# Reordering of the rotary-query steps within the attention pipeline on the Scalar and Vector engines

A Trainium2 kernel in raw Bass, reviewed for correctness before it was run.

## The reference

~~~python
import numpy as np
import jax
import jax.numpy as jnp
def _softmax(x, axis=-1):
    return jax.nn.softmax(x, axis=axis)
def _gelu(x):
    return jax.nn.gelu(x, approximate=True)
def _silu(x):
    return jax.nn.silu(x)
def _sigmoid(x):
    return jax.nn.sigmoid(x)
def _layernorm(x, axis=-1, eps=1e-05):
    m = jnp.mean(x, axis=axis, keepdims=True)
    v = jnp.var(x, axis=axis, keepdims=True)
    return (x - m) / jnp.sqrt(v + eps)
def _scatter_add(tgt, idx, src, axis=0):
    return tgt.at[idx].add(src)
def _segment_sum(src, seg, n):
    return jax.ops.segment_sum(src, seg, n)
kernel_name = 'mk_seq_preln_d1_jaxref_r8_d210f3'
def setup_inputs(seed: int=0):
    np.random.seed(seed)
    _w = jnp.asarray
    def _L0_attn_setup():
        import jax, jax.numpy as jnp
        import numpy as np
        B, S, HID = (2, 256, 256)
        NH, DN, DR, DV, RANK = (16, 128, 64, 128, 64)
        DQK = DN + DR
        SCALE = DQK ** (-0.5)
        EPS = 1e-05
        def _rope(x, theta):
            x1, x2 = (x[..., 0::2], x[..., 1::2])
            c, s = (jnp.cos(theta), jnp.sin(theta))
            return jnp.stack([x1 * c - x2 * s, x1 * s + x2 * c], axis=-1).reshape(x.shape)
        def _layernorm(x, gamma, beta):
            mu = jnp.mean(x, axis=-1, keepdims=True)
            var = jnp.var(x, axis=-1, keepdims=True)
            return (x - mu) * jax.lax.rsqrt(var + EPS) * gamma + beta
        key = jax.random.key(seed)
        ks = jax.random.split(key, 8)
        def xavier(k, fan_in, fan_out, gain=1.0):
            lim = gain * np.sqrt(6.0 / (fan_in + fan_out))
            return jax.random.uniform(k, (fan_in, fan_out), jnp.float32, -lim, lim)
        return {'hidden_states': jax.random.normal(ks[0], (B, S, HID), jnp.float32), 'freqs_cis': jax.random.uniform(ks[1], (S, DR // 2), jnp.float32) * 2.0 * np.pi, 'Wq': xavier(ks[2], HID, NH * DQK), 'Wkv_a': xavier(ks[3], HID, RANK + DR), 'kv_gamma': jnp.ones((RANK,), jnp.float32), 'kv_beta': jnp.zeros((RANK,), jnp.float32), 'Wkv_b': xavier(ks[4], RANK, NH * (DN + DV)), 'Wout': xavier(ks[5], NH * DV, HID, gain=1.0 / np.sqrt(2.0))}
    _L0_attn_in = _L0_attn_setup()
    def _L0_ffn_setup():
        import jax, jax.numpy as jnp
        import numpy as np
        B, S, D = (4, 64, 256)
        E, K, H = (8, 2, 176)
        HS = 2 * 176
        ALPHA = 0.001
        W_SCALE = 0.02
        def _moe_forward(hidden_states, gate_w, w_gate, w_up, w_down, sw_gate, sw_up, sw_down):
            b, s, d = hidden_states.shape
            x = hidden_states.reshape(-1, d)
            T = x.shape[0]
            logits = x @ gate_w
            scores = jax.nn.softmax(logits, axis=-1)
            topk_w, topk_idx = jax.lax.top_k(scores, K)
            mask = jax.nn.one_hot(topk_idx, E, dtype=scores.dtype).sum(axis=1)
            ce = mask.mean(axis=0)
            Pi = scores.mean(axis=0)
            aux_loss = (Pi * ce * E).sum() * ALPHA
            comb = jnp.zeros((T, E), dtype=x.dtype)
            comb = comb.at[jnp.arange(T)[:, None], topk_idx].add(topk_w)
            g = jax.nn.silu(jnp.einsum('td,edh->teh', x, w_gate)) * jnp.einsum('td,edh->teh', x, w_up)
            routed = jnp.einsum('teh,ehd,te->td', g, w_down, comb)
            shared = jax.nn.silu(x @ sw_gate) * (x @ sw_up) @ sw_down
            out = (routed + shared).reshape(b, s, d)
            return (out, aux_loss)
        key = jax.random.key(seed)
        ks = jax.random.split(key, 8)
        rn = lambda k, sh: jax.random.normal(k, sh, dtype=jnp.float32)
        return {'hidden_states': rn(ks[0], (B, S, D)), 'gate_w': rn(ks[1], (D, E)) * W_SCALE, 'w_gate': rn(ks[2], (E, D, H)) * W_SCALE, 'w_up': rn(ks[3], (E, D, H)) * W_SCALE, 'w_down': rn(ks[4], (E, H, D)) * W_SCALE, 'sw_gate': rn(ks[5], (D, HS)) * W_SCALE, 'sw_up': rn(ks[6], (D, HS)) * W_SCALE, 'sw_down': rn(ks[7], (HS, D)) * W_SCALE}
    _L0_ffn_in = _L0_ffn_setup()
    _d = {'L0_attn_hidden_states': _L0_attn_in['hidden_states'], 'L0_attn_freqs_cis': _L0_attn_in['freqs_cis'], 'L0_attn_Wq': _L0_attn_in['Wq'], 'L0_attn_Wkv_a': _L0_attn_in['Wkv_a'], 'L0_attn_kv_gamma': _L0_attn_in['kv_gamma'], 'L0_attn_kv_beta': _L0_attn_in['kv_beta'], 'L0_attn_Wkv_b': _L0_attn_in['Wkv_b'], 'L0_attn_Wout': _L0_attn_in['Wout'], 'L0_ffn_gate_w': _L0_ffn_in['gate_w'], 'L0_ffn_w_gate': _L0_ffn_in['w_gate'], 'L0_ffn_w_up': _L0_ffn_in['w_up'], 'L0_ffn_w_down': _L0_ffn_in['w_down'], 'L0_ffn_sw_gate': _L0_ffn_in['sw_gate'], 'L0_ffn_sw_up': _L0_ffn_in['sw_up'], 'L0_ffn_sw_down': _L0_ffn_in['sw_down']}
    _x0 = _d['L0_attn_hidden_states']
    _d['L0_attn_hidden_states'] = jax.random.normal(jax.random.fold_in(jax.random.key(seed), 1), (8, 256, 256), dtype=_x0.dtype)
    del _x0
    return _d
def reference(L0_attn_hidden_states, L0_attn_freqs_cis, L0_attn_Wq, L0_attn_Wkv_a, L0_attn_kv_gamma, L0_attn_kv_beta, L0_attn_Wkv_b, L0_attn_Wout, L0_ffn_gate_w, L0_ffn_w_gate, L0_ffn_w_up, L0_ffn_w_down, L0_ffn_sw_gate, L0_ffn_sw_up, L0_ffn_sw_down):
    def _L0_attn_ref(hidden_states, freqs_cis, Wq, Wkv_a, kv_gamma, kv_beta, Wkv_b, Wout):
        import jax, jax.numpy as jnp
        import numpy as np
        B, S, HID = (2, 256, 256)
        NH, DN, DR, DV, RANK = (16, 128, 64, 128, 64)
        DQK = DN + DR
        SCALE = DQK ** (-0.5)
        EPS = 1e-05
        def _rope(x, theta):
            x1, x2 = (x[..., 0::2], x[..., 1::2])
            c, s = (jnp.cos(theta), jnp.sin(theta))
            return jnp.stack([x1 * c - x2 * s, x1 * s + x2 * c], axis=-1).reshape(x.shape)
        def _layernorm(x, gamma, beta):
            mu = jnp.mean(x, axis=-1, keepdims=True)
            var = jnp.var(x, axis=-1, keepdims=True)
            return (x - mu) * jax.lax.rsqrt(var + EPS) * gamma + beta
        b, s, _ = hidden_states.shape
        max_len = freqs_cis.shape[0]
        pos = jnp.arange(s) % max_len
        theta = freqs_cis[pos]
        q = (hidden_states @ Wq).reshape(b, s, NH, DQK)
        q_nope, q_rope = (q[..., :DN], q[..., DN:])
        q_rope = _rope(q_rope, theta[None, :, None, :])
        kv = hidden_states @ Wkv_a
        kv_c, k_rope = (kv[..., :RANK], kv[..., RANK:])
        k_rope = _rope(k_rope, theta[None, :, :])
        kv_c = _layernorm(kv_c, kv_gamma, kv_beta)
        kvb = (kv_c @ Wkv_b).reshape(b, s, NH, DN + DV)
        k_nope, v = (kvb[..., :DN], kvb[..., DN:])
        k = jnp.concatenate([k_nope, jnp.broadcast_to(k_rope[:, :, None, :], (b, s, NH, DR))], axis=-1)
        q = jnp.concatenate([q_nope, q_rope], axis=-1)
        scores = jnp.einsum('bthd,bshd->btsh', q, k) * SCALE
        weights = jax.nn.softmax(scores.astype(jnp.float32), axis=2).astype(q.dtype)
        attn = jnp.einsum('btsh,bshd->bthd', weights, v).reshape(b, s, NH * DV)
        return attn @ Wout
    def _L0_ffn_ref(hidden_states, gate_w, w_gate, w_up, w_down, sw_gate, sw_up, sw_down):
        import jax, jax.numpy as jnp
        import numpy as np
        B, S, D = (4, 64, 256)
        E, K, H = (8, 2, 176)
        HS = 2 * 176
        ALPHA = 0.001
        W_SCALE = 0.02
        def _moe_forward(hidden_states, gate_w, w_gate, w_up, w_down, sw_gate, sw_up, sw_down):
            b, s, d = hidden_states.shape
            x = hidden_states.reshape(-1, d)
            T = x.shape[0]
            logits = x @ gate_w
            scores = jax.nn.softmax(logits, axis=-1)
            topk_w, topk_idx = jax.lax.top_k(scores, K)
            mask = jax.nn.one_hot(topk_idx, E, dtype=scores.dtype).sum(axis=1)
            ce = mask.mean(axis=0)
            Pi = scores.mean(axis=0)
            aux_loss = (Pi * ce * E).sum() * ALPHA
            comb = jnp.zeros((T, E), dtype=x.dtype)
            comb = comb.at[jnp.arange(T)[:, None], topk_idx].add(topk_w)
            g = jax.nn.silu(jnp.einsum('td,edh->teh', x, w_gate)) * jnp.einsum('td,edh->teh', x, w_up)
            routed = jnp.einsum('teh,ehd,te->td', g, w_down, comb)
            shared = jax.nn.silu(x @ sw_gate) * (x @ sw_up) @ sw_down
            out = (routed + shared).reshape(b, s, d)
            return (out, aux_loss)
        out, _aux = _moe_forward(hidden_states, gate_w, w_gate, w_up, w_down, sw_gate, sw_up, sw_down)
        return out
    x = L0_attn_hidden_states
    x = x + _L0_attn_ref(_layernorm(x, axis=-1), L0_attn_freqs_cis, L0_attn_Wq, L0_attn_Wkv_a, L0_attn_kv_gamma, L0_attn_kv_beta, L0_attn_Wkv_b, L0_attn_Wout)
    x = x + _L0_ffn_ref(_layernorm(x, axis=-1), L0_ffn_gate_w, L0_ffn_w_gate, L0_ffn_w_up, L0_ffn_w_down, L0_ffn_sw_gate, L0_ffn_sw_up, L0_ffn_sw_down)
    return x
_drawn_inputs = setup_inputs
def setup_inputs(seed=0):
    import zlib
    import numpy as np
    out = dict(_drawn_inputs(seed))
    spreads = {'L0_attn_kv_gamma': (1.0, 0.6), 'L0_attn_kv_beta': (0.0, 0.415)}
    factors = {'L0_attn_freqs_cis': 8.0,
     'L0_attn_Wq': 8.0,
     'L0_attn_Wkv_a': 4.793,
     'L0_ffn_gate_w': 8.0,
     'L0_ffn_w_gate': 8.0,
     'L0_ffn_w_up': 8.0,
     'L0_ffn_w_down': 8.0,
     'L0_ffn_sw_gate': 2.881,
     'L0_ffn_sw_up': 2.851,
     'L0_ffn_sw_down': 2.845}
    for name, (base, spread) in spreads.items():
        noise = np.random.default_rng([zlib.crc32(name.encode()), seed]).standard_normal(out[name].shape)
        drawn = base * np.exp(spread * noise) if base else spread * noise
        out[name] = jnp.asarray(drawn.astype(out[name].dtype))
    for name, factor in factors.items():
        out[name] = (out[name] * factor).astype(out[name].dtype)
    return out
~~~

## The kernel before

This version passed the check below.

Parts that the change does not touch are left out, as marked.

~~~python
from contextlib import ExitStack
import concourse.bass as bass
from concourse import mybir
F32 = mybir.dt.float32
F32R = mybir.dt.float32r
ALU = mybir.AluOpType
ACT = mybir.ActivationFunctionType
AX = mybir.AxisListType
P = 128
B, S, D = 8, 256, 256
NT = S // P
KD = D // P
NH, DN, DR, DV, RANK = 16, 128, 64, 128, 64
DQK = DN + DR
NP = NH // 2
HR = DR // 2
E, H = 8, 176
EH = E * H
HS = 2 * H
ER = EH // P
ES = -(-HS // P)
CH = ES + ER
LO = 32
CK = LO + E
TOP = 2
SCALE = float(DQK) ** -0.5
EPS = 1e-5
STAGE = 6
WO = 4
TW = 2 * P + 3 * RANK
# ... lines 31 to 42 left out
class AllEvents:
    def __init__(self, nc, ctx):
        def count(name, per_round, head=0):
            return Events(ctx.enter_context(nc.semaphore(name)), per_round, head)
# ... lines 47 to 62 left out
        self.swap_done = count("swap_done", NP)
        self.qhi_done = count("qhi_done", NP)
        self.ohi_done = count("ohi_done", NP)
        self.exp_done = count("exp_done", NH)
# ... lines 67 to 73 left out
        self.qcos_done = count("qcos_done", NP)
        self.qlo_done = count("qlo_done", NP)
        self.olo_done = count("olo_done", NP, head=1)
        self.max_done = count("max_done", NH)
# ... lines 78 to 109 left out
        self.latent_zero = ctx.enter_context(nc.semaphore("latent_zero"))
        self.ones_set = ctx.enter_context(nc.semaphore("ones_set"))
class Layer:
    def __init__(self, nc, ctx):
        def sb(name, shape, dt=F32):
            return ctx.enter_context(nc.sbuf_tensor(name, shape, dt))
        def bank(name):
            return ctx.enter_context(nc.psum_tensor(name, [P, 2, S], F32))
# ... lines 118 to 142 left out
def weights(nc, L, d):
    with ExitStack() as ctx:
        def sb(name, shape, dt=F32):
            return ctx.enter_context(nc.sbuf_tensor(name, shape, dt))
        def sem(name):
            return ctx.enter_context(nc.semaphore(name))
# ... lines 149 to 361 left out
def loop(nc, L, d):
    ev = L.events
    with ExitStack() as ctx:
        def sb(name, shape, dt=F32):
            return ctx.enter_context(nc.sbuf_tensor(name, shape, dt))
# ... lines 367 to 432 left out
        def _(pe):
# ... lines 434 to 462 left out
            def scores(i, h):
                p, n = divmod(h, 2)
                pe.wait_ge(ev.qlo_done.sem, ev.qlo_done.upto(i, p + 1))
                if h == 0:
                    pe.wait_ge(ev.klo_done.sem, ev.klo_done.upto(i, 1))
# ... lines 468 to 479 left out
                elif h == 1:
                    pe.wait_ge(ev.kn_done.sem, ev.kn_done.upto(i, 1))
                else:
                    pe.wait_ge(ev.plo_done.sem, ev.plo_done.upto(i, h - 1))
                for c in range(NT):
                    for j in range(NT):
                        last = nc.tensor.transpose(L.ps_t[h % 2][:, c, tile(j)], probs[h % 3][:, j, tile(c)], L.ident[:, :])
                last.then_inc(ev.t_full.sem, 1)
            def attend(i, h):
                p, n = divmod(h, 2)
                pe.wait_ge(ev.plo_done.sem, ev.plo_done.upto(i, h + 1))
                if n == 0:
                    pe.wait_ge(ev.olo_done.sem, ev.olo_done.upto(i, p))
                if h == 0:
                    pe.wait_ge(ev.kvlo_done.sem, ev.kvlo_done.upto(i, 1))
                twice = "p n c -> p (n c)"
                last = three(L.ps_o[:, n, :],
                             [(kv_hi[:, c, :, :].rearrange(twice), kv_lo[:, c, :, :].rearrange(twice),
                               pT_hi[h % 3][:, c, :], pT_lo[h % 3][:, c, :]) for c in range(NT)])
                last.then_inc(ev.pv_done.sem, 1)
            def project(i, p):
                pe.wait_ge(ev.olo_done.sem, ev.olo_done.upto(i, p + 1))
                if p == 0:
                    pe.wait_ge(ev.osb_done.sem, ev.osb_done.before(i, 1))
                for j in range(NT):
                    last = three(L.ps_y[:, j, :], [(o_hi[p % 2][:, tile(j)], o_lo[p % 2][:, tile(j)], L.wo_hi[:, p, :], L.wo_lo[:, p, :])],
                                 start=p == 0 and j == 0, stop=p == NP - 1, skip=True)
                last.then_inc(ev.out_done.sem, 1)
            def attention(i):
                pe.wait_ge(ev.xalo_done.sem, ev.xalo_done.upto(i, 1))
                query(i, 0)
                query(i, 1)
                for p in range(NP + 4):
                    if p < NP:
                        scores(i, 2 * p)
                    if 3 <= p < NP + 3:
                        project(i, p - 3)
                    if 1 <= p < NP + 1:
                        turn(i, 2 * p - 2)
                    if 2 <= p < NP + 2:
                        attend(i, 2 * p - 4)
                        attend(i, 2 * p - 3)
                    if p < NP:
                        scores(i, 2 * p + 1)
                    if p + 2 < NP:
                        query(i, p + 2)
                    if 1 <= p < NP + 1:
                        turn(i, 2 * p - 1)
            def gate_up(i, m):
                if m < 2:
                    pe.wait_ge(ev.qcos_done.sem, ev.qcos_done.upto(i, NP - 1 + m))
                else:
                    pe.wait_ge(ev.su_done.sem, ev.su_done.upto(i, m - 1))
                rows = chunk_rows(m)
                for n in range(2):
                    if m < ES:
                        cols = slice(m * P, m * P + rows)
                        w = [(L.sgu_hi[:, n * KD + k, cols], L.sgu_lo[:, n * KD + k, cols]) for k in range(KD)]
                    else:
                        hi, lo = ((L.mg_hi, L.mg_lo), (L.mu_hi, L.mu_lo))[n]
                        w = [(hi[:, k, tile(m - ES)], lo[:, k, tile(m - ES)]) for k in range(KD)]
                    last = three(L.ps_q[m % 2][0:rows, n, :],
                                 [(*w[k], xf_hi[:, k, :], xf_lo[:, k, :]) for k in range(KD)])
                last.then_inc(ev.gu_full.sem, 1)
            def spread(i, m):
                c = m - ES
                if c == 0:
                    pe.wait_ge(ev.combhi_done.sem, ev.combhi_done.upto(i, 1))
                if c >= 2:
                    pe.wait_ge(ev.cb_done.sem, ev.cb_done.upto(i, c - 1))
                nc.tensor.matmul(L.ps_s[c % 2][:, 0, :], L.sel[:, tile(c)], cT[:, :], start=True, stop=True
                                 ).then_inc(ev.cb_full.sem, 1)
            def down(i, m):
                pe.wait_ge(ev.ulo_done.sem, ev.ulo_done.upto(i, m + 1))
                if m == 0:
                    pe.wait_ge(ev.x2_done.sem, ev.x2_done.upto(i, 1))
                rows = chunk_rows(m)
                hi, lo, c = (L.sd_hi, L.sd_lo, m) if m < ES else (L.md_hi, L.md_lo, m - ES)
                for j in range(NT):
                    last = three(L.ps_y[:, j, :], [(u_hi[m % 3][0:rows, tile(j)], u_lo[m % 3][0:rows, tile(j)],
                                                    hi[0:rows, c, :], lo[0:rows, c, :])],
                                 start=m == 0 and j == 0, stop=m == CH - 1, skip=True)
                last.then_inc(ev.down_done.sem, 1)
            def experts(i, prep):
                pe.wait_ge(ev.xhf_done.sem, ev.xhf_done.upto(i, 1))
                pe.wait_ge(ev.plo_done.sem, ev.plo_done.upto(i, NH))
                for k in range(KD):
                    for j in range(NT):
                        last = nc.tensor.transpose(L.ps_t[0][:, k, tile(j)], xhat[:, j, tile(k)], L.ident[:, :])
                last.then_inc(ev.xf_turned.sem, 1)
                pe.wait_ge(ev.xfhi_done.sem, ev.xfhi_done.upto(i, 1))
                pe.wait_ge(ev.xflo_done.sem, ev.xflo_done.upto(i, 1))
                pe.wait_ge(ev.exp_done.sem, ev.exp_done.upto(i, NH))
                for j in range(NT):
                    last = three(L.ps_s[0][:, 0, j * E:(j + 1) * E],
                                 [(xf_hi[:, k, tile(j)], xf_lo[:, k, tile(j)], L.gw_hi[:, k, :], L.gw_lo[:, k, :]) for k in range(KD)])
                last.then_inc(ev.logits_full.sem, 1)
                for m in range(CH + 2):
                    if m < CH:
                        gate_up(i, m)
                    if m == ES - 1:
                        pe.wait_ge(ev.comb_done.sem, ev.comb_done.upto(i, 1))
                        for j in range(NT):
                            last = nc.tensor.transpose(L.ps_s[1][:, 0, tile(j)], comb2[:, j, :], L.ident[:, :])
                        last.then_inc(ev.comb_turned.sem, 1)
                    if ES <= m < CH:
                        spread(i, m)
                    if m >= 2:
                        down(i, m - 2)
                    if prep:
                        if m == 4:
                            prep_turn(i + 1)
                        if m == 6:
                            prep_kv(i + 1)
                        if m == 11:
                            prep_k(i + 1)
            prep_turn(0)
            prep_kv(0)
            prep_k(0)
            with pe.Fori(0, B - 1) as i:
                attention(i)
                experts(i, True)
            attention(B - 1)
            experts(B - 1, False)
        @block.scalar
        def _(act):
            copy = lambda out, src: nc.scalar.activation(out, src, ACT.Copy)
            def prep_x(r):
                act.wait_ge(ev.xa_turned.sem, ev.xa_turned.upto(r, 1))
                copy(xa_hi[:, :, :], L.ps_t[0][:, :, :]).then_inc(ev.xahi_done.sem, 1)
            def prep_k(r):
                act.wait_ge(ev.k_turned.sem, ev.k_turned.upto(r, 1))
                copy(kT_hi[:, :], L.ps_t[0][:, 0, :]).then_inc(ev.khi_done.sem, 1)
            def swap(i, p):
                act.wait_ge(ev.q_full.sem, ev.q_full.upto(i, p + 1))
                if p >= 1:
                    act.wait_ge(ev.qrot_done.sem, ev.qrot_done.upto(i, p))
                copy(qswap[even, :, :], L.ps_q[p % 2][odd, :, :])
                copy(qswap[odd, :, :], L.ps_q[p % 2][even, :, :]).then_inc(ev.swap_done.sem, 1)
            def query_hi(i, p):
                act.wait_ge(ev.qrot_done.sem, ev.qrot_done.upto(i, p + 1))
                if p >= 2:
                    act.wait_ge(ev.s_full.sem, ev.s_full.upto(i, 2 * p - 2))
                copy(q_hi[p % 2][:, :, :], qf[:, :, :]).then_inc(ev.qhi_done.sem, 1)
            def exps(i, h):
                act.wait_ge(ev.max_done.sem, ev.max_done.upto(i, h + 1))
                if h >= 3:
                    act.wait_ge(ev.t_full.sem, ev.t_full.upto(i, h - 2))
                for j in range(NT):
                    last = nc.scalar.activation(probs[h % 3][:, j, :], L.ps_s[h % 2][:, j, :], ACT.Exp,
                                                bias=nmax[:, h, j:j + 1], accum_out=rsum[:, h, j:j + 1])
                last.then_inc(ev.exp_done.sem, 1)
            def probs_hi(i, h):
                act.wait_ge(ev.t_full.sem, ev.t_full.upto(i, h + 1))
                if h >= 3:
                    act.wait_ge(ev.pv_done.sem, ev.pv_done.upto(i, h - 2))
                copy(pT_hi[h % 3][:, :, :], L.ps_t[h % 2][:, :, :]).then_inc(ev.phi_done.sem, 1)
            def attended_hi(i, p):
                act.wait_ge(ev.pv_done.sem, ev.pv_done.upto(i, 2 * p + 2))
                if p >= 2:
                    act.wait_ge(ev.out_done.sem, ev.out_done.upto(i, p - 1))
                for n in range(2):
                    last = copy(o_hi[p % 2][half[n], :], L.ps_o[half[n], n, :])
                last.then_inc(ev.ohi_done.sem, 1)
            def attention(i):
                swap(i, 0)
                query_hi(i, 0)
                swap(i, 1)
                for p in range(NP + 3):
                    if 2 <= p < NP + 2:
                        probs_hi(i, 2 * p - 3)
                    if p < NP:
                        exps(i, 2 * p)
                    if 1 <= p < NP + 1:
                        probs_hi(i, 2 * p - 2)
                    if 2 <= p < NP + 2:
                        attended_hi(i, p - 2)
                    if p + 1 < NP:
                        query_hi(i, p + 1)
                    if p < NP:
                        exps(i, 2 * p + 1)
                    if p + 2 < NP:
                        swap(i, p + 2)
            def experts(i, prep):
                act.wait_ge(ev.xf_turned.sem, ev.xf_turned.upto(i, 1))
                copy(xf_hi[:, :, :], L.ps_t[0][:, :, :]).then_inc(ev.xfhi_done.sem, 1)
                act.wait_ge(ev.lmax_done.sem, ev.lmax_done.upto(i, 1))
                for j in range(NT):
                    last = nc.scalar.activation(eprob[:, j, :], L.ps_s[0][:, 0, j * E:(j + 1) * E], ACT.Exp,
                                                bias=lmax[:, j:j + 1], accum_out=esum[:, j:j + 1])
                last.then_inc(ev.gate_exp_done.sem, 1)
                for m in range(CH):
                    act.wait_ge(ev.gu_full.sem, ev.gu_full.upto(i, m + 1))
                    if m >= 2:
                        act.wait_ge(ev.su_done.sem, ev.su_done.upto(i, m - 1))
                    rows = chunk_rows(m)
                    nc.scalar.activation(gate[m % 2][0:rows, :], L.ps_q[m % 2][0:rows, 0, :], ACT.Silu).then_inc(ev.silu_done.sem, 1)
                    if m == ES - 1:
                        act.wait_ge(ev.comb_turned.sem, ev.comb_turned.upto(i, 1))
                        copy(cT[:, :], L.ps_s[1][0:CK, 0, :]).then_inc(ev.combhi_done.sem, 1)
                    if prep:
                        if m == 4:
                            prep_x(i + 1)
                        if m == 11:
                            prep_k(i + 1)
            prep_x(0)
            prep_k(0)
            with act.Fori(0, B - 1) as i:
                attention(i)
                experts(i, True)
            attention(B - 1)
            experts(B - 1, False)
        @block.vector
        def _(dve):
            vec = nc.vector
            def minus_hi(lo, src, hi):
                return vec.tensor_tensor(lo, src, hi.bitcast(F32), ALU.subtract)
            class Steps:
                def __init__(self, events, i):
                    self.events, self.i, self.n = events, i, 0
                def __call__(self, ins, carry=False):
                    self.n += 1
                    ins.then_inc(self.events.sem, 1)
                    dve.wait_ge(self.events.sem, self.events.upto(self.i, self.n))
                    if carry:
                        vec.memset(carrier[:, :], 0.0)
                def end(self):
                    assert self.n == self.events.per_round
            def moments(step, src, mean, var, done):
                for j in range(NT):
                    last = vec.bn_stats(bn[:, j, :], src(j))
                step(last, carry=True)
                for j in range(NT):
                    last = vec.bn_aggr(mean[:, j, :], bn[:, j, :])
                step(last)
                vec.tensor_scalar(var[:, :], mean[:, :, 1], EPS, None, ALU.add).then_inc(done.sem, 1)
            def normalise(out, src, mean, rstd, done):
                for j in range(NT):
                    last = vec.tensor_scalar(out(j), src(j), mean[:, j, 0:1], rstd[:, j:j + 1], ALU.subtract, ALU.mult)
                last.then_inc(done.sem, 1)
            def kv_tile(j):
                return L.ps_t[1][:, 0, j * P:j * P + RANK]
            def prep_moments(r, step):
                dve.wait_ge(ev.x_loaded.sem, ev.x_loaded.upto(r, 16))
                moments(step, lambda j: xin[:, j, :], mean_a, var_a, ev.vara_done)
            def prep_normal(r):
                dve.wait_ge(ev.vara_done.sem, ev.vara_done.upto(r, 1))
                dve.wait_ge(ev.rsa_done.sem, ev.rsa_done.upto(r, 1))
                normalise(lambda j: xhat[:, j, :], lambda j: xin[:, j, :], mean_a, rstd_a, ev.xha_done)
            def prep_x(r):
                dve.wait_ge(ev.xahi_done.sem, ev.xahi_done.upto(r, 1))
                minus_hi(xa_lo[:, :, :], L.ps_t[0][:, :, :], xa_hi[:, :, :]).then_inc(ev.xalo_done.sem, 1)
            def prep_kv(r, step):
                dve.wait_ge(ev.kv_full.sem, ev.kv_full.upto(r, 1))
                moments(step, kv_tile, mean_k, var_k, ev.vark_done)
                rot = L.ps_t[1][:, 0, :].rearrange("p (j n) -> p j n", j=NT)
                evens, odds = rot[:, :, RANK::2], rot[:, :, RANK + 1::2]
                for n, (x, trig) in enumerate(((evens, L.kcos), (odds, L.ksin), (evens, L.ksin), (odds, L.kcos))):
                    last = vec.tensor_tensor(krot[:, n, :, :], x, trig[:, :, :], ALU.mult)
                last.then_inc(ev.kr_done.sem, 1)
            def prep_kn(r):
                dve.wait_ge(ev.vark_done.sem, ev.vark_done.upto(r, 1))
                dve.wait_ge(ev.rsk_done.sem, ev.rsk_done.upto(r, 1))
                normalise(lambda j: kp[:, j, 0:RANK], kv_tile, mean_k, rstd_k, ev.kn_done)
            def prep_k(r):
                dve.wait_ge(ev.khi_done.sem, ev.khi_done.upto(r, 1))
                minus_hi(kT_lo[:, :], L.ps_t[0][:, 0, :], kT_hi[:, :]).then_inc(ev.klo_done.sem, 1)
            def query_cos(i, p):
                dve.wait_ge(ev.swap_done.sem, ev.swap_done.upto(i, p + 1))
                if p >= 1:
                    dve.wait_ge(ev.qhi_done.sem, ev.qhi_done.upto(i, p))
                vec.tensor_tensor(qf[:, :, :], L.ps_q[p % 2][:, :, :], L.qcos[:, :].unsqueeze(1).to_broadcast([P, 2, S]),
                                  ALU.mult).then_inc(ev.qcos_done.sem, 1)
            def query_lo(i, p):
                dve.wait_ge(ev.qhi_done.sem, ev.qhi_done.upto(i, p + 1))
                minus_hi(q_lo[p % 2][:, :, :], qf[:, :, :], q_hi[p % 2][:, :, :]).then_inc(ev.qlo_done.sem, 1)
            def maxima(i, h):
                dve.wait_ge(ev.s_full.sem, ev.s_full.upto(i, h + 1))
                vec.tensor_reduce(nmax[:, h, :], L.ps_s[h % 2][:, :, :], AX.X, ALU.max, negate=True).then_inc(ev.max_done.sem, 1)
            def inverse(i, h):
                dve.wait_ge(ev.exp_done.sem, ev.exp_done.upto(i, h + 1))
                vec.reciprocal(rinv[:, h, :], rsum[:, h, :]).then_inc(ev.rinv_done.sem, 1)
            def probs_lo(i, h):
                dve.wait_ge(ev.phi_done.sem, ev.phi_done.upto(i, h + 1))
                minus_hi(pT_lo[h % 3][:, :, :], L.ps_t[h % 2][:, :, :], pT_hi[h % 3][:, :, :]).then_inc(ev.plo_done.sem, 1)
            def attended_lo(i, p):
                dve.wait_ge(ev.ohi_done.sem, ev.ohi_done.upto(i, p + 1))
                for n in range(2):
                    last = minus_hi(o_lo[p % 2][half[n], :], L.ps_o[half[n], n, :], o_hi[p % 2][half[n], :])
                last.then_inc(ev.olo_done.sem, 1)
            def attention(i):
                query_cos(i, 0)
                query_lo(i, 0)
                for p in range(NP + 3):
                    if p < NP:
                        maxima(i, 2 * p)
                    if p + 1 < NP:
                        query_cos(i, p + 1)
                    if 2 <= p < NP + 2:
                        probs_lo(i, 2 * p - 3)
                    if p < NP:
                        inverse(i, 2 * p)
                    if 1 <= p < NP + 1:
                        probs_lo(i, 2 * p - 2)
                    if p < NP:
                        maxima(i, 2 * p + 1)
                    if 2 <= p < NP + 2:
                        attended_lo(i, p - 2)
                    if p < NP:
                        inverse(i, 2 * p + 1)
                    if p + 1 < NP:
                        query_lo(i, p + 1)
            def experts(i, prep):
                step = Steps(ev.ffn_step, i)
                dve.wait_ge(ev.out_done.sem, ev.out_done.upto(i, NP))
                dve.wait_ge(ev.out_stored.sem, ev.out_stored.before(i, 16))
                vec.tensor_tensor(x2[:, :, :], L.ps_y[:, :, :], xin[:, :, :], ALU.add).then_inc(ev.x2_done.sem, 1)
                dve.wait_ge(ev.x2_done.sem, ev.x2_done.upto(i, 1))
                moments(step, lambda j: x2[:, j, :], mean_f, var_f, ev.varf_done)
                dve.wait_ge(ev.varf_done.sem, ev.varf_done.upto(i, 1))
                dve.wait_ge(ev.rsf_done.sem, ev.rsf_done.upto(i, 1))
                normalise(lambda j: xhat[:, j, :], lambda j: x2[:, j, :], mean_f, rstd_f, ev.xhf_done)
                dve.wait_ge(ev.xfhi_done.sem, ev.xfhi_done.upto(i, 1))
                minus_hi(xf_lo[:, :, :], L.ps_t[0][:, :, :], xf_hi[:, :, :]).then_inc(ev.xflo_done.sem, 1)
                dve.wait_ge(ev.logits_full.sem, ev.logits_full.upto(i, 1))
                vec.tensor_reduce(lmax[:, :], L.ps_s[0][:, 0, 0:NT * E].rearrange("p (j e) -> p j e", j=NT), AX.X, ALU.max,
                                  negate=True).then_inc(ev.lmax_done.sem, 1)
                dve.wait_ge(ev.gate_exp_done.sem, ev.gate_exp_done.upto(i, 1))
                step(vec.reciprocal(einv[:, :], esum[:, :]))
                for j in range(NT):
                    last = vec.tensor_scalar(score[:, j, 0:E], eprob[:, j, :], einv[:, j:j + 1], None, ALU.mult)
                step(last, carry=True)
                for j in range(NT):
                    last = vec.max(top[:, j, :], score[:, j, 0:E])
                step(last)
                step(vec.tensor_copy(top[:, :, TOP:E], L.sentinel[:, 0:E - TOP].unsqueeze(1).to_broadcast([P, NT, E - TOP])),
                     carry=True)
                for j in range(NT):
                    last = vec.match_replace(rest[:, j, :], top[:, j, :], score[:, j, :], 0.0)
                step(last)
                step(vec.tensor_tensor(comb[:, :, :], score[:, :, 0:E], rest[:, :, 0:E], ALU.subtract))
                step(vec.tensor_copy(comb2[:, :, 0:E].bitcast(F32R), comb[:, :, :]))
                vec.tensor_tensor(comb2[:, :, LO:CK], comb[:, :, :], comb2[:, :, 0:E], ALU.subtract).then_inc(ev.comb_done.sem, 1)
                step.end()
                prep_step = Steps(ev.prep_step, i + 1) if prep else None
                for m in range(CH):
                    rows = chunk_rows(m)
                    dve.wait_ge(ev.silu_done.sem, ev.silu_done.upto(i, m + 1))
                    up, act = L.ps_q[m % 2][0:rows, 1, :], gate[m % 2][0:rows, :]
                    if m >= 2:
                        dve.wait_ge(ev.ulo_done.sem, ev.ulo_done.upto(i, m - 1))
                    if m < ES:
                        vec.tensor_tensor(unit[m % 2][0:rows, :], up, act, ALU.mult).then_inc(ev.su_done.sem, 1)
                    else:
                        c = m - ES
                        vec.tensor_tensor(prod[m % 2][:, :], up, act, ALU.mult).then_inc(ev.su_done.sem, 1)
                        dve.wait_ge(ev.su_done.sem, ev.su_done.upto(i, m + 1))
                        dve.wait_ge(ev.cb_full.sem, ev.cb_full.upto(i, c + 1))
                        vec.tensor_tensor(unit[m % 2][:, :], L.ps_s[c % 2][:, 0, :], prod[m % 2][:, :], ALU.mult
                                          ).then_inc(ev.cb_done.sem, 1)
                    if prep:
                        if m == 1:
                            prep_moments(i + 1, prep_step)
                        if m == 3:
                            prep_normal(i + 1)
                        if m == 5:
                            prep_x(i + 1)
                        if m == 8:
                            prep_kv(i + 1, prep_step)
                        if m == 9:
                            prep_kn(i + 1)
                        if m == 12:
                            prep_k(i + 1)
                            prep_step.end()
                dve.wait_ge(ev.down_done.sem, ev.down_done.upto(i, CH))
                vec.tensor_tensor(x2[:, :, :], L.ps_y[:, :, :], x2[:, :, :], ALU.add).then_inc(ev.osb_done.sem, 1)
            vec.tensor_copy(score[:, :, E:2 * E], L.sentinel[:, :].unsqueeze(1).to_broadcast([P, NT, E]))
            vec.memset(comb2[:, :, :], 0.0)
            vec.memset(qswap[0:RANK, :, :], 0.0).then_inc(ev.latent_zero, 1)
            step = Steps(ev.prep_step, 0)
            prep_moments(0, step)
            prep_normal(0)
            prep_x(0)
            prep_kv(0, step)
            prep_kn(0)
            prep_k(0)
            step.end()
            with dve.Fori(0, B - 1) as i:
                attention(i)
                experts(i, True)
            attention(B - 1)
            experts(B - 1, False)
        @block.gpsimd
        def _(pool):
            gp = nc.gpsimd
            def hi_of(hi, src):
                ones = one[0:src.shape[0], 0:1]
                while ones.ndim < src.ndim:
                    ones = ones.unsqueeze(1)
                return gp.tensor_tensor(hi, src, ones.to_broadcast(list(src.shape)), ALU.mult)
            def power(var, rstd, ready, done, r):
                pool.wait_ge(ready.sem, ready.upto(r, 1))
                gp.tensor_tensor(rstd[:, :], var[:, :], L.minus_half[:, :], ALU.pow).then_inc(done.sem, 1)
            def prep_kp(r):
                pool.wait_ge(ev.kr_done.sem, ev.kr_done.upto(r, 1))
                gp.tensor_tensor(kp[:, :, RANK:RANK + HR], krot[:, 0, :, :], krot[:, 1, :, :], ALU.subtract)
                gp.tensor_tensor(kp[:, :, RANK + HR:P], krot[:, 2, :, :], krot[:, 3, :, :], ALU.add)
                pool.wait_ge(ev.kn_done.sem, ev.kn_done.upto(r, 1))
                lat = kp[:, :, 0:RANK]
                wide = lambda t: t[:, :].unsqueeze(1).to_broadcast([P, NT, RANK])
                gp.tensor_tensor(lat, lat, wide(L.gamma), ALU.mult).then_inc(ev.kp_part.sem, 1)
                pool.wait_ge(ev.kp_part.sem, ev.kp_part.upto(r, 1))
                gp.tensor_tensor(lat, lat, wide(L.beta), ALU.add).then_inc(ev.kp_done.sem, 1)
                pool.wait_ge(ev.kp_done.sem, ev.kp_done.upto(r, 1))
                for n in range(2):
                    last = hi_of(kv_hi[:, :, n, :], lat)
                last.then_inc(ev.kvhi_done.sem, 1)
                pool.wait_ge(ev.kvhi_done.sem, ev.kvhi_done.upto(r, 1))
                for n in range(2):
                    last = gp.tensor_tensor(kv_lo[:, :, n, :], lat, kv_hi[:, :, n, :].bitcast(F32), ALU.subtract)
                last.then_inc(ev.kvlo_done.sem, 1)
            def rotate(i, p):
                pool.wait_ge(ev.swap_done.sem, ev.swap_done.upto(i, p + 1))
                gp.tensor_tensor(qswap[:, :, :], qswap[:, :, :], L.qsin[:, :].unsqueeze(1).to_broadcast([P, 2, S]), ALU.mult).then_inc(ev.qrot_part.sem, 1)
                pool.wait_ge(ev.qrot_part.sem, ev.qrot_part.upto(i, p + 1))
                pool.wait_ge(ev.qcos_done.sem, ev.qcos_done.upto(i, p + 1))
                gp.tensor_tensor(qf[:, :, :], qf[:, :, :], qswap[:, :, :], ALU.add).then_inc(ev.qrot_done.sem, 1)
            def normal(i, h):
                pool.wait_ge(ev.rinv_done.sem, ev.rinv_done.upto(i, h + 1))
                gp.tensor_tensor(probs[h % 3][:, :, :], probs[h % 3][:, :, :], rinv[:, h, :].unsqueeze(2).to_broadcast([P, NT, S]),
                                 ALU.mult).then_inc(ev.pn_done.sem, 1)
            def attention(i):
                rotate(i, 0)
                for p in range(NP):
                    if p + 1 < NP:
                        rotate(i, p + 1)
                    normal(i, 2 * p)
                    normal(i, 2 * p + 1)
            def experts(i, prep):
                power(var_f, rstd_f, ev.varf_done, ev.rsf_done, i)
                for m in range(CH):
                    if m < ES:
                        pool.wait_ge(ev.su_done.sem, ev.su_done.upto(i, m + 1))
                    else:
                        pool.wait_ge(ev.cb_done.sem, ev.cb_done.upto(i, m - ES + 1))
                    if m >= 3:
                        pool.wait_ge(ev.down_done.sem, ev.down_done.upto(i, m - 2))
                    hi_of(u_hi[m % 3], unit[m % 2][:, :]).then_inc(ev.uhi_done.sem, 1)
                    pool.wait_ge(ev.uhi_done.sem, ev.uhi_done.upto(i, m + 1))
                    gp.tensor_tensor(u_lo[m % 3], unit[m % 2][:, :], u_hi[m % 3].bitcast(F32),
                                     ALU.subtract).then_inc(ev.ulo_done.sem, 1)
                    if prep:
                        if m == 1:
                            power(var_a, rstd_a, ev.vara_done, ev.rsa_done, i + 1)
                        if m == 8:
                            power(var_k, rstd_k, ev.vark_done, ev.rsk_done, i + 1)
                        if m == 9:
                            prep_kp(i + 1)
            gp.memset(one[:, :], 1.0).then_inc(ev.ones_set, 1)
            pool.wait_ge(ev.ones_set, 1)
            pool.wait_ge(ev.latent_zero, 1)
            power(var_a, rstd_a, ev.vara_done, ev.rsa_done, 0)
            power(var_k, rstd_k, ev.vark_done, ev.rsk_done, 0)
            prep_kp(0)
            with pool.Fori(0, B - 1) as i:
                attention(i)
                experts(i, True)
            attention(B - 1)
            experts(B - 1, False)
def layer(nc, d):
    with ExitStack() as ctx:
        L = Layer(nc, ctx)
        weights(nc, L, d)
        loop(nc, L, d)
_INS = {"L0_attn_hidden_states": "x", "L0_attn_freqs_cis": "freqs", "L0_attn_Wq": "Wq", "L0_attn_Wkv_a": "Wkv_a",
        "L0_attn_kv_gamma": "gamma", "L0_attn_kv_beta": "beta", "L0_attn_Wkv_b": "Wkv_b", "L0_attn_Wout": "Wout",
        "L0_ffn_gate_w": "gate_w", "L0_ffn_w_gate": "w_gate", "L0_ffn_w_up": "w_up", "L0_ffn_w_down": "w_down",
        "L0_ffn_sw_gate": "sw_gate", "L0_ffn_sw_up": "sw_up", "L0_ffn_sw_down": "sw_down"}
def kernel(**inputs):
    import numpy as np
    import concourse.bacc as bacc
    from concourse.bass_utils import run_bass_kernel_spmd
    nc = bacc.Bacc("TRN2", target_bir_lowering=False, num_devices=1)
    arrays, d = {}, {}
    for name, short in _INS.items():
        a = np.ascontiguousarray(inputs[name])
        arrays[f"{short}_dram"] = a
        d[short] = nc.dram_tensor(f"{short}_dram", a.shape, F32, kind="ExternalInput").ap()
    d["out"] = nc.dram_tensor("out_dram", (B, S, D), F32, kind="ExternalOutput").ap()
# ... lines 969 to 972 left out
~~~

## The change

The change brings the next head pair's query forward in each attention trip, so that the Tensor engine can start its scores sooner. The Vector engine issues `query_cos` before the even head's maximum and `query_lo` before the odd head's. The Scalar engine issues `query_hi` before it drains the attended output. `query_cos` now waits on `qlo_done`, which covers both readers of `qf`.

~~~diff
--- before.py
+++ after.py
@@ -651,12 +651,12 @@
                     if p < NP:
                         exps(i, 2 * p)
                     if 1 <= p < NP + 1:
                         probs_hi(i, 2 * p - 2)
+                    if p + 1 < NP:
+                        query_hi(i, p + 1)
                     if 2 <= p < NP + 2:
                         attended_hi(i, p - 2)
-                    if p + 1 < NP:
-                        query_hi(i, p + 1)
                     if p < NP:
                         exps(i, 2 * p + 1)
                     if p + 2 < NP:
                         swap(i, p + 2)
@@ -746,9 +746,9 @@
                 minus_hi(kT_lo[:, :], L.ps_t[0][:, 0, :], kT_hi[:, :]).then_inc(ev.klo_done.sem, 1)
             def query_cos(i, p):
                 dve.wait_ge(ev.swap_done.sem, ev.swap_done.upto(i, p + 1))
                 if p >= 1:
-                    dve.wait_ge(ev.qhi_done.sem, ev.qhi_done.upto(i, p))
+                    dve.wait_ge(ev.qlo_done.sem, ev.qlo_done.upto(i, p))
                 vec.tensor_tensor(qf[:, :, :], L.ps_q[p % 2][:, :, :], L.qcos[:, :].unsqueeze(1).to_broadcast([P, 2, S]),
                                   ALU.mult).then_inc(ev.qcos_done.sem, 1)
             def query_lo(i, p):
                 dve.wait_ge(ev.qhi_done.sem, ev.qhi_done.upto(i, p + 1))
@@ -770,26 +770,26 @@
             def attention(i):
                 query_cos(i, 0)
                 query_lo(i, 0)
                 for p in range(NP + 3):
+                    if p + 1 < NP:
+                        query_cos(i, p + 1)
                     if p < NP:
                         maxima(i, 2 * p)
-                    if p + 1 < NP:
-                        query_cos(i, p + 1)
                     if 2 <= p < NP + 2:
                         probs_lo(i, 2 * p - 3)
                     if p < NP:
                         inverse(i, 2 * p)
                     if 1 <= p < NP + 1:
                         probs_lo(i, 2 * p - 2)
+                    if p + 1 < NP:
+                        query_lo(i, p + 1)
                     if p < NP:
                         maxima(i, 2 * p + 1)
                     if 2 <= p < NP + 2:
                         attended_lo(i, p - 2)
                     if p < NP:
                         inverse(i, 2 * p + 1)
-                    if p + 1 < NP:
-                        query_lo(i, p + 1)
             def experts(i, prep):
                 step = Steps(ev.ffn_step, i)
                 dve.wait_ge(ev.out_done.sem, ev.out_done.upto(i, NP))
                 dve.wait_ge(ev.out_stored.sem, ev.out_stored.before(i, 16))
~~~

## The check

The check is the build for the chip, then a run in the instruction-level simulator with its race detector on. The run must end, and the outputs must be finite and agree with the reference within bounds. The ways it can end:

A. it passes
B. a data race: two accesses to the same memory (SBUF, PSUM or DRAM) that nothing orders, a PSUM bank conflict among them
C. a semaphore race: a wait that different increments can meet, or an increment or clear that is not ordered with a wait and can change what the wait sees
D. deadlock or hang: instructions wait on each other for ever, whether the build finds the cycle, the simulator stops, or the run times out
E. NaN or inf turns up in an output or on the way
F. wrong values: finite, but they differ from the reference by more than the check allows
G. a read of memory that was never written or still holds another tile's data, or an access out of bounds
H. the build refuses the kernel: no space, an operand or instruction that the hardware rules do not allow, or a check of the builder such as low-precision accumulation
I. the chip stops the program with an error

## The review, before the run

**`qf`, the single-buffered query.** Pair p goes through `query_cos(p)` (DVE writes), `rotate(p)` (Pool adds in place), `query_hi(p)` (ACT reads) and `query_lo(p)` (DVE reads).
- The next write waits `ev.qlo_done.upto(i, p)`, so `query_lo(p-1)` has completed.
- `query_lo(p-1)` itself waited `qhi_done.upto(i, p)`, and `query_hi` waited `qrot_done`. Dropping the direct `qhi_done` wait therefore loses no order.
- At p=0 `query_lo(0)` and `query_cos(1)` are now adjacent on DVE. The new wait covers that write-after-read.

**Counts.** `qlo_done` and `qhi_done` are both `count(..., NP)` with no head. `query_lo` is the only visible incrementer of `qlo_done`, once per pair. `query_cos(p+1)` needs p+1 increments; `query_lo(0)` precedes the loop and `query_lo(p)` was issued in trip p-1. There is no self-wait on a later instruction.

**`q_hi` and `q_lo`, two slots.** `query_hi(p)` waits `s_full.upto(i, 2*p-2)`, so scores 0 to 2p-3 have finished, including both heads of pair p-2. `query_lo(p)` inherits this through `qhi_done`.

**`qswap`.** `swap(p)` waits `qrot_done` p. `rotate` waits `swap_done` and `qcos_done`. Unchanged.

**Deadlock, steady trip p.**
- DVE's head, `query_cos(p+1)`, needs `swap(p+1)` from the end of ACT trip p-1. That needs `query(p+1)`, which PE issues after scores(2p-1) and before turn(2p-3), and `rotate(p)`. Neither needs `maxima(2p)`.
- `query_lo(p+1)` needs `query_hi(p+1)`, behind `exps(2p)` and `probs_hi(2p-2)`. `maxima(2p)` precedes it on DVE. turn(2p-2) needs normal(2p-2) and probs_lo(2p-4), both from trip p-1.
- `rotate(p+1)` follows normal(2p-1), which needs inverse(2p-1) from trip p-1.
- `maxima(2p+1)` needs scores(2p+1), behind attend(2p-4) and attend(2p-3). Those need probs_lo(2p-3), which comes earlier in the DVE trip, and attended_lo(p-3) from trip p-1.
- `attended_hi(p-2)` needs attend(2p-3) and project(p-4). Nothing before it on ACT needs its result.
- Trips 0 to 2 close by hand. At p=7 all the moved steps drop out together, and the tail is unchanged.

**PSUM banks.** Each `[P, 2, S]` fp32 tensor fills 2 KiB, one bank. `query_cos(p+1)` reads `ps_q[(p+1)%2]` after `swap_done` orders it behind ACT's read. PE's next write of that bank is query(p+3), which follows scores(2p+3), and that waits for `qlo_done` p+2. The Trainium skill's PSUM page treats ACT and DVE reads of one bank and quadrant as a collision. `ps_s`, `ps_t` and `ps_o` keep their ACT/DVE handoffs through `max_done`, `phi_done` and `ohi_done`.

**Least trusted place: transitive order lost through `qlo_done`.** Formerly `query_lo(p+1)` followed `inverse(2p+1)`, so scores(2p+2) and scores(2p+3) could not start before both `ps_s` banks were drained. Now `qlo_done` p+2 implies only `exp_done` 2p+1.
- Bank 0 is still covered. For p≥1 bank 1 is covered through attend(2p-1), which needs probs_lo(2p-1) and hence inverse(2p+1).
- scores(3) is not covered: PE runs scores(2), turn(0), scores(3), and none of these implies exps(1). It needs its own `exp_done` wait, which would be in the omitted lines 468–479.
- The omitted span has room for that wait, and the author states such waits even when redundant: `kn_done` in `turn` and `exp_done` before the logits. It is very probably there.

**Other uses.** `attended_lo` moving after `query_lo` removes no needed order, since `project` and `attend` wait on `olo_done` themselves. `pT_lo` reuse goes through `phi_done` and ACT's `pv_done` wait; `probs` reuse through `t_full`. The next round's `query_cos(0)` follows `query_lo(7)` on DVE as before.

**Build, numerics, reads.** Operands, shapes and arithmetic are unchanged, and no read comes before its first write. The DVE instructions that moved have no pair of SBUF inputs in different quadrants.

Chances: A 89%, B 5%, C 1%, D 3%, E 0.3%, F 0.7%, G 0.3%, H 0.5%, I 0.2%.
Forecast: A

## The result

The version passed the check.

## An earlier try

An earlier version of this change failed with a data race:

~~~text
RaceCondition: Single-core race (core 0)
WRITE(qf) without proper synchronization with prior op READ(qf) which is DVE instruction #85, but this WRITE is only synchronized with DVE instructions through #84.
Prior Instruction I-3100 : DVE TensorTensor wait:S[qhi_done]>=R[DVE_tmp_3095] out=[dt.float32r@q_lo0_set:[[512, 128], [1, 512]]] in=[dt.float32@qf_set:[[512, 128], [1, 512]], dt.float32@q_hi0_set:[[512, 128], [1, 512]]] op=AluOpType.subtract  update:S[qlo_done]++1
Current Instruction I-3105 : DVE TensorTensor wait:S[qhi_done]>=R[DVE_tmp_3095] out=[dt.float32@qf_set:[[512, 128], [1, 512]]] in=[dt.float32@ps_q1_set:[[512, 128], [1, 512]], dt.float32@qcos_set:[[256, 128], [0, 2], [1, 256]]] op=AluOpType.mult  update:S[qcos_done]++1
~~~

From that version to this one:

~~~diff
--- before.py
+++ after.py
@@ -741,19 +741,19 @@
                 dve.wait_ge(ev.vark_done.sem, ev.vark_done.upto(r, 1))
                 dve.wait_ge(ev.rsk_done.sem, ev.rsk_done.upto(r, 1))
                 normalise(lambda j: kp[:, j, 0:RANK], kv_tile, mean_k, rstd_k, ev.kn_done)
             def prep_k(r):
                 dve.wait_ge(ev.khi_done.sem, ev.khi_done.upto(r, 1))
                 minus_hi(kT_lo[:, :], L.ps_t[0][:, 0, :], kT_hi[:, :]).then_inc(ev.klo_done.sem, 1)
             def query_cos(i, p):
                 dve.wait_ge(ev.swap_done.sem, ev.swap_done.upto(i, p + 1))
                 if p >= 1:
-                    dve.wait_ge(ev.qhi_done.sem, ev.qhi_done.upto(i, p))
+                    dve.wait_ge(ev.qlo_done.sem, ev.qlo_done.upto(i, p))
                 vec.tensor_tensor(qf[:, :, :], L.ps_q[p % 2][:, :, :], L.qcos[:, :].unsqueeze(1).to_broadcast([P, 2, S]),
                                   ALU.mult).then_inc(ev.qcos_done.sem, 1)
             def query_lo(i, p):
                 dve.wait_ge(ev.qhi_done.sem, ev.qhi_done.upto(i, p + 1))
                 minus_hi(q_lo[p % 2][:, :, :], qf[:, :, :], q_hi[p % 2][:, :, :]).then_inc(ev.qlo_done.sem, 1)
             def maxima(i, h):
                 dve.wait_ge(ev.s_full.sem, ev.s_full.upto(i, h + 1))
                 vec.tensor_reduce(nmax[:, h, :], L.ps_s[h % 2][:, :, :], AX.X, ALU.max, negate=True).then_inc(ev.max_done.sem, 1)
             def inverse(i, h):
~~~

## Which parts matter

Each of these was run through the same check:

- the change without its part at lines 655 to 658 (from `if 2 <= p < NP + 2:`) of the kernel before: passed the check
- the change without its part at lines 750 to 750 (from `dve.wait_ge(ev.qhi_done.sem, ev.qhi_done.upto(i, p))`) of the kernel before: failed with a data race ("RaceCondition: Single-core race (core 0) / WRITE(qf) without proper synchronization with prior op READ(qf) which is DVE instruction #85, but this WRITE is only synchronized with DVE instructions through #84. / Prior Instruction I-3100 : DVE TensorTensor wait:S[qhi_done]>=R[DVE_tmp_3095] out=[dt.float32r@q_lo0_set:[[512, 128], [1, 512]]] in=[dt.float32@qf_set:[[512, 128], [1, 512]], dt.float32@q_hi0_set:[[512, 128], [1, 512]]] op=AluOpType.subtract  update:S[qlo_done]++1")
- the change without its part at lines 774 to 777 (from `if p < NP:`) of the kernel before: passed the check

## Why

The version holds because the write that was moved earlier now waits for the last reader of `qf`, and every other moved step keeps its own wait.

**`qf`, write after read on DVE.** There is one `qf` buffer. `query_lo(p)` reads it and `query_cos(p+1)` overwrites it, both on DVE.

In the kernel before, `query_cos` waited for `swap_done` and `qhi_done`, and neither covers the `query_lo` of the pair before. The order came from a neighbour. `maxima(2p)` stood in front of `query_cos(p+1)` and waits `ev.s_full.upto(i, h + 1)`. The Tensor engine raises `s_full` for head 2p only after `pe.wait_ge(ev.qlo_done.sem, ev.qlo_done.upto(i, p + 1))`, so `query_lo(p)` had completed.

The change puts `query_cos(p+1)` in front of `maxima(2p)`, and that cover is gone. At the start of `attention`, `query_cos(i, 0)`, `query_lo(i, 0)` and `query_cos(i, 1)` now follow one another on DVE.

The earlier try had this order with the old wait, and failed: "WRITE(qf) without proper synchronization with prior op READ(qf)". The read writes `q_lo0_set` and the later write reads `ps_q1_set`, so an even pair is followed by an odd one. Both instructions wait for `S[qhi_done]>=R[DVE_tmp_3095]`. That matches `query_lo(p)` and `query_cos(p+1)`, which both asked for `upto(i, p + 1)` of `qhi_done`, so the second wait ordered nothing that the first had not.

The passing version waits `dve.wait_ge(ev.qlo_done.sem, ev.qlo_done.upto(i, p))`. Putting only that line back to `qhi_done` brought the same race back.

**The ACT read of `qf`.** Dropping the `qhi_done` wait loses nothing. `query_lo(p-1)` itself waits `ev.qhi_done.upto(i, p)` before it raises `qlo_done`.

**The count.** `upto(i, p)` covers `query_lo(0)` to `query_lo(p-1)`, all earlier on DVE than `query_cos(p)`. With `upto(i, p + 1)`, `query_cos(p)` would wait for `query_lo(p)`, which stands behind it in the same queue, and would never start (not run). With `upto(i, p - 1)` the read in question would again be uncovered (not run).

**The next round.** `query_cos(0)` has no wait of its own on a reader of `qf`. `maxima(14)` supplies it: `query_lo(7)` is issued in trip 6, and `maxima(14)` in trip 7 waits for scores(14), which waits for eight increments of `qlo_done`.

**`q_hi` and `q_lo` slots.** `query_hi(p)` still waits `ev.s_full.upto(i, 2 * p - 2)`, so pair p-2 has been read. `query_lo(p)` inherits this through `qhi_done`.

**The other moves.** The change without the ACT swap (lines 655 to 658) passed, and so did the change without the early `query_cos` (lines 774 to 777), with the new wait kept. Neither move is needed for correctness.

**What the evidence does not settle.**
- The earlier `query_lo` was not run with its part left out.
- The old order at the head of the trip with the old wait and the early `query_lo` was not run; by the argument above, `maxima` would cover it.
- The order of scores(3) after `exps(1)` on the second `ps_s` bank rests on lines left out; the pass only says that some order is there.
- The error names one pair of instructions, so whether later trips would also have been reported under the old wait is not shown.

## On a chip

The orders traced here rest on semaphores in the code, so they should not depend on simulated timing, but no chip run is shown, and no timing shows whether the earlier query saves anything. The Trainium skill's VectorE page reports stale same-engine reads after writes when no semaphore separates two DVE instructions. It gives no measurement for a write after a read like this one, so whether the earlier try would have gone wrong on silicon is open.

## The review in hindsight

The forecast was right. The deciding step was the line that `query_lo(0)` and `query_cos(1)` "are now adjacent on DVE" and that "The new wait covers that write-after-read". The earlier try and the run without line 750 both failed on the read and write of `qf` that this step names.

The review did not say why the old wait had been enough: `maxima(2p)` stood in between and carried `qlo_done` through `s_full`. Saying so would have explained why the wait had to change along with the order.

One argument was too weak. "The next round's `query_cos(0)` follows `query_lo(7)` on DVE as before" leans on program order, which the earlier try shows the detector did not accept for a DVE read of `qf` and the DVE write after it. The conclusion stands, through `maxima(14)` and its `s_full` wait.

The place it called least trusted, scores(3) against the second `ps_s` bank, depends on lines left out. It said so, and the pass agrees with its guess that an order exists.

## What to carry to other kernels

When an instruction is moved ahead of another on the same engine, list the waits of the one it passes: they may have supplied an order that its own wait never stated. The compute write that reuses a single buffer needs a wait, direct or through other waits, or for a reader on the same engine an explicit drain, behind every compute reader, even when a reader is the preceding instruction of the same engine: the detector here did not take DVE program order as enough. When such a wait is changed, check that its count reaches the reader in question, that it covers no instruction that stands behind the wait on the same engine, and that the dropped wait is implied by the new one.
